# A change to a kernel

A Trainium2 kernel in raw Bass. Each change is traced through the code before it is run; then its result is given, and at the end why.

## The inputs

From the reference program:

~~~python
kernel_name = 'mk_adj_preln_d1_adj_r2_99bdff'
_drawn_inputs = setup_inputs
def setup_inputs(seed: int=0):
    np.random.seed(seed)
    _w = jnp.asarray
    def _rec_inputs():
        import jax
        import jax.numpy as jnp
        _gk = jax.random.key(seed)
        x = 7.22e-05 + 1 * jax.random.normal(jax.random.fold_in(_gk, 1), (16, 512, 512), jnp.float32)
        _a = jax.random.bernoulli(jax.random.fold_in(_gk, 2), 0.00390625, (16, 512, 512))
        _a = jnp.logical_or(_a, jnp.swapaxes(_a, -1, -2))
        _a = jnp.logical_or(_a, jnp.eye(512, dtype=bool))
        adj = _a.astype(jnp.int32)
        return (x, adj)
    x, adj = _rec_inputs()
    def _L0_gnn_setup():
        import jax, jax.numpy as jnp
        import numpy as np
        import math
        D_MODEL = 512
        N_HEADS = 16
        D_HEAD = D_MODEL // N_HEADS
        B, S = (4, 1024)
        key = jax.random.key(seed)
        ks = jax.random.split(key, 10)
        x = jax.random.normal(ks[0], (B, S, D_MODEL), dtype=jnp.float32)
        mask = jax.random.randint(ks[1], (B, S, S), 0, 2, dtype=jnp.int32)
        eye = jnp.eye(S, dtype=jnp.int32)[None]
        mask = jnp.maximum(mask, eye)
        std = 1.0 / math.sqrt(D_MODEL)
        Wq = jax.random.normal(ks[2], (D_MODEL, D_MODEL), dtype=jnp.float32) * std
        Wk = jax.random.normal(ks[3], (D_MODEL, D_MODEL), dtype=jnp.float32) * std
        Wv = jax.random.normal(ks[4], (D_MODEL, D_MODEL), dtype=jnp.float32) * std
        Wo = jax.random.normal(ks[5], (D_MODEL, D_MODEL), dtype=jnp.float32) * std
        bq = jnp.zeros((D_MODEL,), dtype=jnp.float32)
        bk = jnp.zeros((D_MODEL,), dtype=jnp.float32)
        bv = jnp.zeros((D_MODEL,), dtype=jnp.float32)
        bo = jnp.zeros((D_MODEL,), dtype=jnp.float32)
        return {'x': x, 'mask': mask, 'Wq': Wq, 'bq': bq, 'Wk': Wk, 'bk': bk, 'Wv': Wv, 'bv': bv, 'Wo': Wo, 'bo': bo}
    _L0_gnn_all = _L0_gnn_setup()
    _L0_gnn_in = {k: v for k, v in _L0_gnn_all.items() if k in ('Wq', 'bq', 'Wk', 'bk', 'Wv', 'bv', 'Wo', 'bo')}
    del _L0_gnn_all
    return {'x': x, 'adj': adj, 'L0_gnn_Wq': _L0_gnn_in['Wq'], 'L0_gnn_bq': _L0_gnn_in['bq'], 'L0_gnn_Wk': _L0_gnn_in['Wk'], 'L0_gnn_bk': _L0_gnn_in['bk'], 'L0_gnn_Wv': _L0_gnn_in['Wv'], 'L0_gnn_bv': _L0_gnn_in['bv'], 'L0_gnn_Wo': _L0_gnn_in['Wo'], 'L0_gnn_bo': _L0_gnn_in['bo']}
def setup_inputs(seed=0):
    import zlib
    import numpy as np
    out = dict(_drawn_inputs(seed))
    spreads = {'L0_gnn_bq': (0.0, 0.645),
     'L0_gnn_bk': (0.0, 0.8),
     'L0_gnn_bv': (0.0, 0.1),
     'L0_gnn_bo': (0.0, 0.1)}
    factors = {}
    for name, (base, spread) in spreads.items():
        noise = np.random.default_rng([zlib.crc32(name.encode()), seed]).standard_normal(out[name].shape)
        drawn = base * np.exp(spread * noise) if base else spread * noise
        out[name] = jnp.asarray(drawn.astype(out[name].dtype))
    for name, factor in factors.items():
        out[name] = (out[name] * factor).astype(out[name].dtype)
    return out
~~~

## The kernel

This version passes the check below.

~~~python
from contextlib import ExitStack
import concourse.bass as bass
from concourse import mybir
ALU = mybir.AluOpType
ACT = mybir.ActivationFunctionType
F32 = mybir.dt.float32
F32R = mybir.dt.float32r
BF16 = mybir.dt.bfloat16
I32 = mybir.dt.int32
P = 128
HEADS = 16
GROUP = 4
NT = 4
SLOTS = 64
S1_AT, S2_AT = 35, 60
ADJ_AT = (17, 24, 30, 36)
BIAS_AT = (24, 30, 36, 46)
MASKED = -2.0 ** 100
LN_EPS = 1e-5
STACK = 96
P_RING = 8
VECTOR_MASKED = (0, 1, 2, 4, 5, 6)
TILES = ([("o", t) for t in range(4)]
         + [("q", 0), ("k", 0), ("v", 0), ("q", 1), ("k", 1), ("v", 1), ("q", 2), ("k", 2),
            ("v", 2), ("v", 3), ("q", 3), ("k", 3)])
FIRST_TILES = [None, ("v", 0), ("v", 1), ("v", 2), ("q", 0), ("k", 0), ("v", 3), ("q", 1), ("k", 1), None, ("q", 2),
               ("k", 2), None, None, ("q", 3), ("k", 3)]
QKV_TILES = [x for x in TILES if x[0] != "o"]
FIRST_QKV_TILES = [x for x in FIRST_TILES if x]
QK_ORDER = [x for x in TILES if x[0] in "qk"]
TURNS = {1: [("h", 0, 0)], 5: [("h", 1, 0)], 8: [("c", 1, -1)], 10: [("h", 2, 0)], 13: [("h", 3, 0)],
         24: [("c", 2, -1)], 40: [("c", 3, -1)], 53: [("m", 0, 0)], 56: [("c", 0, 0)], 61: [("m", 1, 0)]}
RING = []
for _u in range(SLOTS):
    _c = [x for x in TURNS.get(_u, ()) if x[0] == "c"]
    RING += _c + [("s", _u)] + [x for x in TURNS.get(_u, ()) if x not in _c]
LAST_OUT_AT = {20: (0, 0), 24: (0, 1), 37: (0, 2), 38: (0, 3), 39: (1, 0), 40: (1, 1), 41: (1, 2), 42: (1, 3), 50: (2, 0),
               52: (2, 1), 54: (2, 2), 56: (2, 3)}
O_HI_AT = {16: 0, 31: 1, 47: 2, 63: 3}
O_LO_AT = {17: 0, 32: 1, 48: 2, 63: 3}
C_AT = {4: (1, -1), 20: (2, -1), 36: (3, -1), 52: (0, 0)}
def attention_block(nc, x, adj, Wq, bq, Wk, bk, Wv, bv, Wo, bo, out):
    B, S, D = x.shape
    DH = D // HEADS
    SCALE = float(DH) ** -0.5
    assert S == NT * P and D == NT * P and DH * GROUP == P
    x_rows = x.rearrange("b (t p) d -> (b t) p d", p=P)
    adj_rows = adj.rearrange("b (t p) d -> (b t) p d", p=P)
    out_rows = out.rearrange("b (t p) d -> (b t) p d", p=P)
    with ExitStack() as ctx:
        def sb(name, shape, dt):
            return ctx.enter_context(nc.sbuf_tensor(name, shape, dt))
        def sem(name):
            return ctx.enter_context(nc.semaphore(name))
        w_hi = {n: sb(f"w{n}_hi", [P, NT, D], F32R) for n in "qkvo"}
        w_lo = {n: sb(f"w{n}_lo", [P, NT, D], F32R) for n in "qkvo"}
        hT_hi = sb("hT_hi", [P, NT, S], F32R)
        hT_lo = sb("hT_lo", [P, NT, S], F32R)
        q_stack = sb("q_stack", [STACK + 2, NT, GROUP, S], F32R)
        k_stack = sb("k_stack", [STACK + 2, NT, GROUP, S], F32R)
        v_sb = sb("v_sb", [P, 2, NT, D], F32)
        oT_hi = sb("oT_hi", [P, NT, S], F32R)
        oT_lo = sb("oT_lo", [P, NT, S], F32R)
        x_tile = sb("x_tile", [P, 2, D], F32)
        adj_tile = sb("adj_tile", [P, S], I32)
        bias_q = sb("bias_q", [P, NT, S], BF16)
        bias_k = sb("bias_k", [P, NT, S], BF16)
        probs = sb("probs", [P, P_RING, S], F32)
        part_hi = sb("part_hi", [P, 2, S], F32R)
        part_lo = sb("part_lo", [P, 2, S], F32R)
        y_tile = sb("y_tile", [P, 2, D], F32)
        cols = sb("cols", [P, 3 * NT + 1], F32)
        bq_col, bk_col, bv_col = (cols[:, NT * i:NT * i + NT] for i in range(3))
        minus_half = cols[:, 3 * NT:3 * NT + 1]
        bo_row = sb("bo_row", [P, D], F32)
        ident = sb("ident", [P, P], F32)
        ident_b = ident[:].bitcast(BF16).rearrange("p (q two) -> p q two", two=2)[:, :, 1]
        stats = sb("stats", [P, 6], F32)
        mean_var = sb("mean_var", [P, 2, 2], F32)
        rstd = sb("rstd", [P, 2, 1], F32)
        neg_max = sb("neg_max", [P, 2, 16], F32)
        exp_sum = sb("exp_sum", [P, 16], F32)
        c_all = sb("c_all", [P, 16], F32)
        c_parts = sb("c_parts", [P, 2, 16], F32R)
        c_rows = sb("c_rows", [32, P], F32R)
        ps1 = ctx.enter_context(nc.psum_tensor("ps1", [P, 3, S], F32))
        ps2 = ctx.enter_context(nc.psum_tensor("ps2", [P, 2, S], F32))
        psP = ctx.enter_context(nc.psum_tensor("psP", [P, 2, S], F32))
        psO = ctx.enter_context(nc.psum_tensor("psO", [P, S], F32))
        w_in = {n: sem(f"w{n}_in") for n in "qko"}
        wv_in = [sem(f"wv_in{t}") for t in range(NT)]
        cols_in, cols_turned, cols_done = sem("cols_in"), sem("cols_turned"), sem("cols_done")
        bo_in, ones_done = sem("bo_in"), sem("ones_done")
        w_hi_done = {n: sem(f"w{n}_hi_done") for n in "qkvo"}
        w_lo_done = {n: sem(f"w{n}_lo_done") for n in "qkvo"}
        first_x_in = [sem("first_x_in2"), sem("first_x_in3")]
        last_y_in = [sem("last_y_in2"), sem("last_y_in3")]
        ident_done = sem("ident_done")
        x_in = [sem("x_in0"), sem("x_in1")]
        adj_in = sem("adj_in")
        y_in = [sem("y_in0"), sem("y_in1")]
        y_out = [sem("y_out0"), sem("y_out1")]
        stack_in = {"q": sem("q_stack_in"), "k": sem("k_stack_in")}
        c_in = sem("c_in")
        stats_done, aggr_done = sem("stats_done"), sem("aggr_done")
        var_done, rstd_done, norm_done = sem("var_done"), sem("rstd_done"), sem("norm_done")
        h_turned, h_hi_done, h_lo_done = sem("h_turned"), sem("h_hi_done"), sem("h_lo_done")
        bias_done = sem("bias_done")
        m_turned, m_done = sem("m_turned"), sem("m_done")
        qkv_done, out_done = sem("qkv_done"), sem("out_done")
        qk_hi_done, qk_lo_done = sem("qk_hi_done"), sem("qk_lo_done")
        v_done = sem("v_done")
        scores1, masked_max, exp1_done = sem("scores1"), sem("masked_max"), sem("exp1_done")
        ln_done, c_sum_done, c_hi_done, c_lo_done = sem("ln_done"), sem("c_sum_done"), sem("c_hi_done"), sem("c_lo_done")
        c_turned, c_rows_done = sem("c_turned"), sem("c_rows_done")
        scores2, exp2_done = sem("scores2"), sem("exp2_done")
        probs_masked = sem("probs_masked")
        pv_done, o_hi_done, o_lo_done = sem("pv_done"), sem("o_hi_done"), sem("o_lo_done")
        y_plus_bo, y_done = sem("y_plus_bo"), sem("y_done")
        w_staged = {"q": probs[:, 0:4, :], "k": probs[:, 4:8, :], "v": v_sb[:, 1, :, :], "o": probs[:, 0:4, :]}
        LAST = B - 1
        last_turn_bank = RING.index(("c", 3, -1)) % 3
        last_out = [psP[:, 0, :], psP[:, 1, :]] + [ps1[:, i, :] for i in range(3) if i != last_turn_bank]
        def x_view(b, t):
            return (y_tile if b == 0 and t >= 2 else x_tile)[:, t % 2, :]
        def x_landed(b, t):
            if b == 0:
                return (first_x_in[t - 2] if t >= 2 else x_in[t]), 16
            return x_in[t % 2], 16 * (2 * b + t // 2)
        def y_view(b, t):
            return (x_tile if b == LAST and t >= 2 else y_tile)[:, t % 2, :]
        def tile_at(k, T):
            if k == 0:
                return FIRST_TILES[T] and FIRST_TILES[T] + (0,)
            kind, n = TILES[T]
            b = k - 2 if kind == "o" else k
            return (kind, n, b) if have(b) and (kind != "o" or b != LAST) else None
        def qkv_before(b, kind, n):
            return 12 * b + (QKV_TILES if b else FIRST_QKV_TILES).index((kind, n))
        def have(b):
            return 0 <= b < B
        def due(count):
            return max(count, 0)
        def pass1(k, u):
            return (k, u - S1_AT) if u >= S1_AT else (k - 1, u + SLOTS - S1_AT)
        def bank1(item):
            return ps1[:, RING.index(item) % 3, :]
        def pass2(k, u):
            return (k, u - S2_AT) if u >= S2_AT else (k - 1, u + SLOTS - S2_AT)
        def masked_before(n):
            return n // 8 * len(VECTOR_MASKED) + sum(i < n % 8 for i in VECTOR_MASKED)
        MASKED_ALL = masked_before(SLOTS)
        def load_stack(queue, b, i):
            if not have(b):
                return
            kind, g = QK_ORDER[i]
            stack = q_stack if kind == "q" else k_stack
            lo_row = 64 if kind == "q" else 32
            queue.wait_ge(scores2, due(64 * (b - 1) + 16 * (g + 1)))
            queue.wait_ge(qk_hi_done, due(8 * b + i + 1))
            hi_rows = [r for r in (0, 32, 64) if r != lo_row]
            for j in range(GROUP):
                queue.dma_start(stack[hi_rows[0]:hi_rows[0] + 32, g, j, :].bitcast(F32),
                             part_hi[32 * j:32 * j + 32, i % 2, :].bitcast(F32)).then_inc(stack_in[kind], 16)
            queue.wait_ge(qk_lo_done, due(8 * b + i + 1))
            for j in range(GROUP):
                queue.dma_start(stack[lo_row:lo_row + 32, g, j, :].bitcast(F32),
                             part_lo[32 * j:32 * j + 32, i % 2, :].bitcast(F32)).then_inc(stack_in[kind], 16)
            for j in range(GROUP):
                queue.dma_start(stack[hi_rows[1]:hi_rows[1] + 32, g, j, :].bitcast(F32),
                             part_hi[32 * j:32 * j + 32, i % 2, :].bitcast(F32)).then_inc(stack_in[kind], 16)
        def blocks(step, first):
            for k in range(first, B + 2):
                step(k, k % 2)
        block = ctx.enter_context(nc.Block())
        @block.sync
        def _(sp):
            def load_x(b, t):
                if have(b):
                    row = 4 * b + t
                    sp.wait_ge(h_turned, due(4 * b + t - 1) if b else 0)
                    sp.dma_start(x_view(b, t), x_rows[bass.ds(row, 1)].rearrange("a p d -> (a p) d")
                                 ).then_inc(x_landed(b, t)[0], 16)
            def load_adj(b, t):
                if have(b):
                    row = 4 * b + t
                    sp.wait_ge(bias_done, due(4 * b + t))
                    sp.dma_start(adj_tile[:], adj_rows[bass.ds(row, 1)].rearrange("a p d -> (a p) d")
                                 ).then_inc(adj_in, 16)
            def load_y(b, t):
                if have(b):
                    row = 4 * b + t
                    if b == LAST and t >= 2:
                        sp.wait_ge(h_turned, 4 * B)
                    else:
                        sp.wait_ge(y_out[t % 2], due(16 * (2 * b + t // 2)))
                    if b == 0 and t < 2:
                        sp.wait_ge(h_turned, 4)
                    sp.dma_start(y_view(b, t), x_rows[bass.ds(row, 1)].rearrange("a p d -> (a p) d")
                                 ).then_inc(last_y_in[t - 2] if b == LAST and t >= 2 else y_in[t % 2], 16)
            def store_y(b, t):
                if have(b):
                    row = 4 * b + t
                    sp.wait_ge(y_done, due(4 * b + t + 1))
                    sp.dma_start(out_rows[bass.ds(row, 1)].rearrange("a p d -> (a p) d"), y_view(b, t)
                                 ).then_inc(y_out[t % 2], 16)
            def load_weight(n, w):
                if n == "o":
                    sp.wait_ge(w_lo_done["q"], 1)
                sp.dma_start(w_staged[n], w.rearrange("(t p) d -> p t d", p=P)).then_inc(w_in[n], 16)
            def step(k, parity):
                for u in range(SLOTS):
                    if u == 1 and k > 0: load_x(k, 2)
                    if u == 5 and k > 0: load_x(k, 3)
                    if u == 12 and k > 0: load_x(k + 1, 0)
                    if u == 15 and k > 0: load_x(k + 1, 1)
                    if u in ADJ_AT and (k or u != ADJ_AT[0]): load_adj(k, ADJ_AT.index(u))
                    if u < 20 and u % 4 == 1 and u >= 5: store_y(k - 2, (u - 5) // 4)
                    if u in (7, 11) and k - 2 != LAST: load_y(k - 2, (u + 1) // 4)
                    if u in (44, 46): load_y(k - 1, (u - 44) // 2)
                    if u in (48, 50) and k - 1 == LAST: load_y(LAST, (u - 44) // 2)
                    if u % 4 == 1:
                        done = tile_at(k, u // 4 - 1) if u >= 4 else tile_at(k - 1, 15)
                        if done and done[0] in "qk" and done != ("k", 0, 0):
                            load_stack(sp, done[2], QK_ORDER.index(done[:2]))
            load_x(0, 0)
            load_x(0, 1)
            for t in range(NT):
                sp.dma_start(w_staged["v"][:, t, :], Wv.rearrange("(t p) d -> p t d", p=P)[:, t, :]).then_inc(wv_in[t], 16)
            load_x(0, 2)
            load_x(0, 3)
            for i, vector in enumerate((bq, bk, bv)):
                sp.dma_start(c_rows[NT * i:NT * i + NT, :].bitcast(F32), vector.rearrange("(t p) -> t p", p=P)).then_inc(cols_in, 16)
            load_weight("q", Wq)
            load_weight("k", Wk)
            sp.dma_start(bo_row[:], bo.rearrange("(a d) -> a d", a=1).to_broadcast([P, D])).then_inc(bo_in, 16)
            load_adj(0, 0)
            load_x(1, 0)
            load_x(1, 1)
            load_weight("o", Wo)
            blocks(step, first=0)
            for s in y_out:
                sp.wait_ge(s, 16 * 2 * B)
        @block.gpsimd
        def _(pool):
            nc.gpsimd.memset(ident[:], 0.0).then_inc(ident_done, 1)
            nc.gpsimd.memset(minus_half, -0.5).then_inc(ident_done, 1)
            pool.wait_ge(ident_done, 2)
            nc.gpsimd.affine_select(out=ident[:], in_=ident[:], compare_op=ALU.not_equal, fill=1.0, base=0,
                                    pattern=[[-1, P]], channel_multiplier=1).then_inc(ident_done, 1)
            def form_rstd(b, t):
                if have(b):
                    pool.wait_ge(aggr_done, due(4 * b + t + 1))
                    nc.gpsimd.tensor_scalar(mean_var[:, t % 2, 1:2], mean_var[:, t % 2, 1:2], LN_EPS, None, ALU.add
                                            ).then_inc(var_done, 1)
                    pool.wait_ge(var_done, due(4 * b + t + 1))
                    nc.gpsimd.tensor_tensor(rstd[:, t % 2, :], mean_var[:, t % 2, 1:2], minus_half, ALU.pow
                                            ).then_inc(rstd_done, 1)
            def add_bo(b, t):
                if have(b):
                    if b == LAST and t >= 2:
                        pool.wait_ge(last_y_in[t - 2], 16)
                    else:
                        pool.wait_ge(y_in[t % 2], due(16 * (2 * b + t // 2 + 1)))
                    nc.gpsimd.tensor_tensor(y_view(b, t), y_view(b, t), bo_row[:], ALU.add
                                            ).then_inc(y_plus_bo, 1)
            def step(k, parity):
                if k > 0:
                    form_rstd(k, 2)
                    if k - 2 != LAST:
                        add_bo(k - 2, 2)
                    form_rstd(k, 3)
                    if k - 2 != LAST:
                        add_bo(k - 2, 3)
                for t in range(2):
                    form_rstd(k + 1, t)
                for t in range(NT if k - 1 == LAST else 2):
                    add_bo(k - 1, t)
            for t in range(NT):
                form_rstd(0, t)
            pool.wait_ge(bo_in, 16)
            blocks(step, first=0)
        @block.scalar
        def _(act):
            def wait_stack_loaded(k, i):
                kind, n = QK_ORDER[i]
                if have(k):
                    act.wait_ge(stack_in[kind], due(192 * (4 * k + n + 1)))
            def load_c(b, g):
                if have(b):
                    act.wait_ge(c_rows_done, due(4 * b + g + 1))
                    for part in range(2):
                        act.dma_start(q_stack[STACK + part:STACK + part + 1, g, :, :].rearrange("a j (t q) -> a (j t) q", q=P).bitcast(F32),
                                      c_rows[16 * part:16 * part + 16, :].bitcast(F32)).then_inc(c_in, 16)
            nc.scalar.preload_act_table_set("natural_log_exp_and_others")
            def split_weight(n):
                act.wait_ge(w_in[n], 16)
                nc.scalar.activation(w_hi[n][:], w_staged[n], ACT.Identity).then_inc(w_hi_done[n], 1)
            def split_wv(t):
                act.wait_ge(wv_in[t], 16)
                nc.scalar.activation(w_hi["v"][:, t, :], w_staged["v"][:, t, :], ACT.Identity).then_inc(w_hi_done["v"], 1)
            def step(k, parity):
                for u in range(SLOTS):
                    if k == 0:
                        if u in (0, 2):
                            split_wv(u)
                            split_wv(u + 1)
                        if u == 3:
                            act.wait_ge(cols_turned, 1)
                            nc.scalar.activation(cols[:, 0:3 * NT], ps2[:, 0, 0:3 * NT], ACT.Identity).then_inc(cols_done, 1)
                        if u == 9: split_weight("q")
                        if u == 14: split_weight("k")
                        if u == 16:
                            act.wait_ge(cols_done, 1)
                        if u == 25: split_weight("o")
                        if u == 59:
                            act.wait_ge(w_lo_done["k"], 1)
                            act.wait_ge(w_lo_done["o"], 1)
                    b, n = pass1(k, u - 1) if u else pass1(k - 1, SLOTS - 1)
                    if have(b):
                        g, qt, j = n // 16, n % 16 // 4, n % 4
                        col = 4 * j + qt
                        act.wait_ge(masked_max, due(64 * b + n + 1))
                        if n % 16 == 0:
                            act.wait_ge(ln_done, due(4 * b + g))
                        item = bank1(("s", (u - 1) % SLOTS))
                        nc.scalar.activation(item, item, ACT.Exp, scale=-1.0,
                                             bias=neg_max[:, g % 2, col:col + 1],
                                             accum_out=exp_sum[:, col:col + 1]).then_inc(exp1_done, 1)
                        if n % 16 == 15:
                            act.wait_ge(exp1_done, due(64 * b + n + 1))
                            act.wait_ge(c_lo_done, due(4 * b + g))
                            nc.scalar.activation(c_all[:], exp_sum[:], ACT.Ln).then_inc(ln_done, 1)
                    if u in O_HI_AT and have(k - 1):
                        g = O_HI_AT[u]
                        act.wait_ge(pv_done, due(16 * (k - 1) + 4 * g + 4))
                        if g == 0:
                            act.wait_ge(out_done, due(4 * (k - 1)))
                        nc.scalar.activation(oT_hi[:, g, :], psO[:], ACT.Identity, bias=bv_col[:, g:g + 1]).then_inc(o_hi_done, 1)
                    if u % 4 == 0:
                        T = (u // 4 - 1) % 16
                        kind, n, b = tile_at(k if u else k - 1, T) or (None, None, None)
                        if kind in ("q", "k"):
                            i = QK_ORDER.index((kind, n))
                            act.wait_ge(qkv_done, due(qkv_before(b, kind, n) + 1))
                            wait_stack_loaded(*((b, i - 2) if i >= 2 else (b - 1, i + 6)))
                            bias = (bq_col if kind == "q" else bk_col)[:, n:n + 1]
                            nc.scalar.activation(part_hi[:, i % 2, :], psP[:, T % 2, :], ACT.Identity, bias=bias).then_inc(qk_hi_done, 1)
                            if (kind, n, b) == ("k", 0, 0):
                                load_stack(act, 0, QK_ORDER.index(("k", 0)))
                        elif kind == "v":
                            act.wait_ge(qkv_done, due(qkv_before(b, kind, n) + 1))
                            act.wait_ge(pv_done, due(16 * (b - 1)))
                            nc.scalar.activation(v_sb[:, parity, n, :], psP[:, T % 2, :], ACT.Identity).then_inc(v_done, 1)
                    b, n = pass2(k, u)
                    if have(b):
                        if n % 4 == 0:
                            act.wait_ge(pv_done, due(16 * b + n // 4 - 1))
                        act.wait_ge(scores2, due(64 * b + n + 1))
                        nc.scalar.activation(probs[:, n % P_RING, :], ps2[:, n % 2, :], ACT.Exp, scale=SCALE
                                             ).then_inc(exp2_done, 1)
                    for kind, n, rel in TURNS.get(u - 1, ()):
                        if kind == "c":
                            load_c(k + rel, n)
                    for kind, n, rel in TURNS.get(u, ()):
                        if kind == "h" and have(k):
                            act.wait_ge(h_turned, due(4 * k + n + 1))
                            if n == 0:
                                act.wait_ge(qkv_done, due(12 * k))
                            nc.scalar.activation(hT_hi[:, :, P * n:P * n + P], bank1((kind, n, rel)).rearrange("p (t q) -> p t q", q=P),
                                                 ACT.Relu).then_inc(h_hi_done, 1)
                        if kind == "m" and have(k):
                            act.wait_ge(m_turned, due(2 * k + n + 1))
                            act.wait_ge(scores2, due(64 * (k - 1) + 48 + 8 * n + 8))
                            act.wait_ge(probs_masked, due(MASKED_ALL * (k - 1) + masked_before(48 + 8 * n + 8)))
                            nc.scalar.activation(bias_k[:, 2 * n:2 * n + 2, :], bank1((kind, n, rel)).bitcast(BF16).rearrange("p (t q) -> p t q", q=S),
                                                 ACT.Identity).then_inc(m_done, 1)
            blocks(step, first=0)
        @block.vector
        def _(dve):
            def wait_stack_loaded(k, i):
                kind, n = QK_ORDER[i]
                if have(k):
                    dve.wait_ge(stack_in[kind], due(192 * (4 * k + n + 1)))
            def ln_stats(b, t):
                if have(b):
                    dve.wait_ge(*x_landed(b, t))
                    dve.wait_ge(aggr_done, due(4 * b + t))
                    nc.vector.bn_stats(stats[:], x_view(b, t)).then_inc(stats_done, 1)
                    dve.wait_ge(norm_done, due(4 * b + t - 1))
                    dve.wait_ge(stats_done, due(4 * b + t + 1))
                    nc.vector.bn_aggr(mean_var[:, t % 2, :], stats[:]).then_inc(aggr_done, 1)
            def normalise(b, t):
                if have(b):
                    dve.wait_ge(rstd_done, due(4 * b + t + 1))
                    nc.vector.tensor_scalar(x_view(b, t), x_view(b, t), mean_var[:, t % 2, 0:1],
                                            rstd[:, t % 2, :], ALU.subtract, ALU.mult).then_inc(norm_done, 1)
            def form_bias(b, t):
                if have(b):
                    dve.wait_ge(m_turned, due(2 * b))
                    dve.wait_ge(masked_max, due(64 * (b - 1) + 48 + 4 * t + 4))
                    dve.wait_ge(adj_in, due(16 * (4 * b + t + 1)))
                    nc.vector.tensor_scalar(bias_q[:, t, :], adj_tile[:], 0.0, MASKED, ALU.is_equal, ALU.mult
                                            ).then_inc(bias_done, 1)
            def form_c(b, g):
                dve.wait_ge(ln_done, due(4 * b + g + 1))
                nc.vector.tensor_tensor(c_all[:], neg_max[:, g % 2, :], c_all[:], ALU.subtract).then_inc(c_sum_done, 1)
                dve.wait_ge(c_sum_done, due(4 * b + g + 1))
                dve.wait_ge(c_turned, due(4 * b + g))
                nc.vector.tensor_scalar(c_parts[:, 0, :], c_all[:], 1.0 / SCALE, None, ALU.mult).then_inc(c_hi_done, 1)
                dve.wait_ge(c_hi_done, due(4 * b + g + 1))
                nc.vector.scalar_tensor_tensor(out=c_parts[:, 1, :], in0=c_all[:], scalar=1.0 / SCALE,
                                               in1=c_parts[:, 0, :].bitcast(F32), op0=ALU.mult, op1=ALU.subtract
                                               ).then_inc(c_lo_done, 1)
            def take_turn(k, kind, n, rel):
                b = k + rel
                if not have(b):
                    return
                if kind == "h":
                    dve.wait_ge(h_hi_done, due(4 * b + n + 1))
                    nc.vector.scalar_tensor_tensor(
                        out=hT_lo[:, :, P * n:P * n + P], in0=bank1((kind, n, rel)).rearrange("p (t q) -> p t q", q=P), scalar=0.0,
                        in1=hT_hi[:, :, P * n:P * n + P].bitcast(F32), op0=ALU.max, op1=ALU.subtract
                    ).then_inc(h_lo_done, 1)
                elif kind == "c":
                    dve.wait_ge(c_turned, due(4 * b + n + 1))
                    dve.wait_ge(c_in, due(32 * (4 * b + n)))
                    nc.vector.tensor_copy(c_rows[:], bank1((kind, n, rel))[0:32, 0:P]).then_inc(c_rows_done, 1)
            def split_weight(n):
                dve.wait_ge(w_hi_done[n], 1)
                nc.vector.tensor_tensor(w_lo[n][:], w_staged[n], w_hi[n][:].bitcast(F32), ALU.subtract).then_inc(w_lo_done[n], 1)
            def split_wv(t):
                dve.wait_ge(w_hi_done["v"], t + 1)
                nc.vector.tensor_tensor(w_lo["v"][:, t, :], w_staged["v"][:, t, :], w_hi["v"][:, t, :].bitcast(F32), ALU.subtract
                                        ).then_inc(w_lo_done["v"], 1)
            def step(k, parity):
                for u in range(SLOTS):
                    if k == 0:
                        if u in (1, 3):
                            split_wv(u - 1)
                            split_wv(u)
                        if u == 3:
                            ln_stats(0, 2)
                            ln_stats(0, 3)
                        if u == 7:
                            normalise(0, 2)
                            normalise(0, 3)
                        if u in (18, 22, 27, 31):
                            nc.vector.memset(k_stack[STACK:STACK + 2, (18, 22, 27, 31).index(u)].bitcast(F32), 1.0).then_inc(ones_done, 1)
                        if u == 12: split_weight("q")
                        if u == 15: split_weight("k")
                        if u == 26: split_weight("o")
                        if u == 16:
                            dve.wait_ge(cols_done, 1)
                    for kind, n, rel in TURNS.get(u, ()):
                        if kind == "c":
                            take_turn(k, kind, n, rel)
                    b, n = pass1(k, u)
                    if have(b):
                        g, qt, j = n // 16, n % 16 // 4, n % 4
                        col = 4 * j + qt
                        if g == 0 and j == 0:
                            dve.wait_ge(bias_done, due(4 * b + qt + 1))
                        dve.wait_ge(scores1, due(64 * b + n + 1))
                        nc.vector.tensor_tensor_reduce(bank1(("s", u)), bank1(("s", u)), bias_q[:, qt, :], -SCALE, 3.0e38,
                                                       ALU.add, ALU.min, neg_max[:, g % 2, col:col + 1]
                                                       ).then_inc(masked_max, 1)
                    b, n = pass2(k, u - 1) if u else pass2(k - 1, SLOTS - 1)
                    if have(b) and n % 8 in VECTOR_MASKED:
                        dve.wait_ge(exp2_done, due(64 * b + n + 1))
                        nc.vector.scalar_tensor_tensor(out=probs[:, n % P_RING, :], in0=bias_k[:, n % 16 // 4, :], scalar=-MASKED,
                                                       in1=probs[:, n % P_RING, :], op0=ALU.add, op1=ALU.min
                                                       ).then_inc(probs_masked, 1)
                    if u in C_AT:
                        g, rel = C_AT[u]
                        if have(k + rel):
                            form_c(k + rel, g)
                    for kind, n, rel in TURNS.get(u - 1, ()):
                        if kind != "c":
                            take_turn(k, kind, n, rel)
                    if u in O_LO_AT and have(k - 1):
                        g = O_LO_AT[u]
                        dve.wait_ge(o_hi_done, due(4 * (k - 1) + g + 1))
                        nc.vector.scalar_tensor_tensor(out=oT_lo[:, g, :], in0=psO[:], scalar=bv_col[:, g:g + 1],
                                                       in1=oT_hi[:, g, :].bitcast(F32), op0=ALU.add, op1=ALU.subtract
                                                ).then_inc(o_lo_done, 1)
                    if u % 4 == 1:
                        T = (u // 4 - 1) % 16
                        done = tile_at(k if u >= 4 else k - 1, T)
                        if k - 2 == LAST and T < NT:
                            done = ("o", T, LAST)
                        kind, n, b = done or (None, None, None)
                        if kind == "o":
                            dve.wait_ge(out_done, due(4 * b + n + 1))
                            dve.wait_ge(y_plus_bo, due(4 * b + n + 1))
                            nc.vector.tensor_tensor(y_view(b, n), last_out[n] if b == LAST else psP[:, T % 2, :], y_view(b, n), ALU.add
                                                    ).then_inc(y_done, 1)
                        elif kind in ("q", "k"):
                            i = QK_ORDER.index((kind, n))
                            dve.wait_ge(qk_hi_done, due(8 * b + i + 1))
                            bias = (bq_col if kind == "q" else bk_col)[:, n:n + 1]
                            wait_stack_loaded(*((b, i - 2) if i >= 2 else (b - 1, i + 6)))
                            nc.vector.scalar_tensor_tensor(out=part_lo[:, i % 2, :], in0=psP[:, T % 2, :], scalar=bias,
                                                           in1=part_hi[:, i % 2, :].bitcast(F32), op0=ALU.add, op1=ALU.subtract
                                                           ).then_inc(qk_lo_done, 1)
                    if u in BIAS_AT: form_bias(k, BIAS_AT.index(u))
                    if k > 0:
                        if u == 4: ln_stats(k, 2)
                        if u == 7: normalise(k, 2)
                        if u == 9: ln_stats(k, 3)
                        if u == 12: normalise(k, 3)
                    if u == 40: ln_stats(k + 1, 0)
                    if u == 42: ln_stats(k + 1, 1)
                    if u == 46: normalise(k + 1, 0)
                    if u == 50: normalise(k + 1, 1)
            ln_stats(0, 0)
            ln_stats(0, 1)
            normalise(0, 0)
            normalise(0, 1)
            blocks(step, first=0)
        @block.tensor
        def _(pe):
            def wait_tile_out(k, T):
                while tile_at(k, T) is None:
                    k, T = (k, T - 2) if T >= 2 else (k - 1, T + 14)
                    if k < 0:
                        return
                kind, n, b = tile_at(k, T)
                if kind == "o":
                    pe.wait_ge(y_done, due(4 * b + n + 1))
                elif kind == "v":
                    pe.wait_ge(v_done, due(4 * b + n + 1))
                else:
                    i = QK_ORDER.index((kind, n))
                    pe.wait_ge(qk_hi_done, due(8 * b + i + 1))
                    pe.wait_ge(qk_lo_done, due(8 * b + i + 1))
            def wait_bank1(k, item):
                at = RING.index(item)
                before = [(k, i) for i in reversed(range(at))] + [(k - 1, i) for i in reversed(range(at, len(RING)))]
                for kb, i in before:
                    if i % 3 != at % 3:
                        continue
                    if RING[i][0] == "s":
                        b, n = pass1(kb, RING[i][1])
                        if have(b):
                            pe.wait_ge(exp1_done, due(64 * b + n + 1))
                            return
                        continue
                    kind, n, rel = RING[i]
                    b = kb + rel
                    if not have(b):
                        continue
                    if kind == "h":
                        pe.wait_ge(h_hi_done, due(4 * b + n + 1))
                        pe.wait_ge(h_lo_done, due(4 * b + n + 1))
                    elif kind == "m":
                        pe.wait_ge(m_done, due(2 * b + n + 1))
                    else:
                        pe.wait_ge(c_rows_done, due(4 * b + n + 1))
                    return
            def three_products(acc, w_h, w_l, m_h, m_l, kt):
                nc.tensor.matmul(acc, w_h, m_h, start=(kt == 0), stop=False)
                nc.tensor.matmul(acc, w_h, m_l, start=False, stop=False)
                return nc.tensor.matmul(acc, w_l, m_h, start=False, stop=(kt == NT - 1))
            def project(k, u):
                T, kt = u // 4, u % 4
                if tile_at(k, T) is None:
                    return
                kind, n, b = tile_at(k, T)
                if kt == 0:
                    wait_tile_out(*((k, T - 2) if T >= 2 else (k - 1, T + 14)))
                    if T == 0:
                        pe.wait_ge(o_hi_done, due(4 * b + 4))
                        pe.wait_ge(o_lo_done, due(4 * b + 4))
                    if T == 4 or k == 0 and kind == "v":
                        pe.wait_ge(h_hi_done, due(4 * b + (4 if T == 4 else n + 1)))
                        pe.wait_ge(h_lo_done, due(4 * b + (4 if T == 4 else n + 1)))
                    if k == 0 and n == 0 and kind in "qk" or b == 0 and T == 0:
                        pe.wait_ge(w_lo_done[kind], 1)
                if k == 0 and n == 0 and kind == "v":
                    pe.wait_ge(w_lo_done["v"], kt + 1)
                acc = psP[:, T % 2, :]
                rows = slice(P * n, P * n + P)
                if kind in "qk":
                    last = three_products(acc, w_hi[kind][:, kt, rows], w_lo[kind][:, kt, rows],
                                          hT_hi[:, kt, :], hT_lo[:, kt, :], kt)
                elif kind == "v":
                    last = three_products(acc, hT_hi[:, kt, rows], hT_lo[:, kt, rows],
                                          w_hi["v"][:, kt, :], w_lo["v"][:, kt, :], kt)
                else:
                    last = three_products(acc, oT_hi[:, kt, rows], oT_lo[:, kt, rows],
                                          w_hi["o"][:, kt, :], w_lo["o"][:, kt, :], kt)
                if kt == NT - 1:
                    last.then_inc(out_done if kind == "o" else qkv_done, 1)
            def turn(k, kind, n, rel):
                b = k + rel
                if not have(b):
                    return
                bank = bank1((kind, n, rel))
                wait_bank1(k, (kind, n, rel))
                if kind == "h":
                    pe.wait_ge(norm_done, due(4 * b + n + 1))
                    for t in range(NT):
                        last = nc.tensor.transpose(bank[:, P * t:P * t + P], x_view(b, n)[:, P * t:P * t + P], ident[:])
                    last.then_inc(h_turned, 1)
                elif kind == "m":
                    pe.wait_ge(bias_done, due(4 * b + 4))
                    for i in range(2 * NT):
                        key_tile, t = 2 * n + i // NT, i % NT
                        last = nc.tensor.transpose(bank[:, 64 * i:64 * i + 64].bitcast(BF16),
                                                   bias_q[:, t, P * key_tile:P * key_tile + P], ident_b)
                    last.then_inc(m_turned, 1)
                else:
                    pe.wait_ge(c_lo_done, due(4 * b + n + 1))
                    nc.tensor.transpose(bank[0:32, 0:P], c_parts[:].rearrange("p a n -> p (a n)").bitcast(F32), ident[:]
                                        ).then_inc(c_turned, 1)
            def project_last(g, n):
                pe.wait_ge(o_hi_done, 4 * LAST + g + 1)
                pe.wait_ge(o_lo_done, 4 * LAST + g + 1)
                if g == 0 and n < 2:
                    pe.wait_ge(y_done, 4 * LAST - 1 + n)
                elif g == 0:
                    pe.wait_ge(exp1_done, 64 * B)
                rows = slice(P * n, P * n + P)
                last = three_products(last_out[n], oT_hi[:, g, rows], oT_lo[:, g, rows], w_hi["o"][:, g, :], w_lo["o"][:, g, :], g)
                if g == NT - 1:
                    last.then_inc(out_done, 1)
            def step(k, parity):
                for u in range(SLOTS):
                    if k == B and u in LAST_OUT_AT:
                        project_last(*LAST_OUT_AT[u])
                    if k == B + 1 and u < NT:
                        project_last(NT - 1, u)
                    if k == 0 and u == 2:
                        pe.wait_ge(cols_in, 48)
                        nc.tensor.transpose(ps2[:, 0, 0:3 * NT], c_rows[0:3 * NT, :].bitcast(F32), ident[0:3 * NT, 0:3 * NT]
                                            ).then_inc(cols_turned, 1)
                    for kind, n, rel in TURNS.get(u, ()):
                        if kind == "c":
                            turn(k, kind, n, rel)
                    b, n = pass1(k, u)
                    if have(b):
                        g, qt, j = n // 16, n % 16 // 4, n % 4
                        if n % 16 == 0:
                            pe.wait_ge(stack_in["q"], due(192 * (4 * b + g + 1)))
                            pe.wait_ge(stack_in["k"], due(192 * (4 * b + g + 1)))
                        wait_bank1(k, ("s", u))
                        nc.tensor.matmul(bank1(("s", u)), q_stack[0:STACK, g, j, P * qt:P * qt + P],
                                         k_stack[0:STACK, g, j, :], start=True, stop=True).then_inc(scores1, 1)
                    b, n = pass2(k, u)
                    if have(b):
                        g, kt, j = n // 16, n % 16 // 4, n % 4
                        if n % 16 == 0:
                            pe.wait_ge(c_in, due(32 * (4 * b + g + 1)))
                        if b == 0 and n == 0:
                            pe.wait_ge(ones_done, 4)
                            pe.wait_ge(cols_done, 1)
                        if g == 0 and j == 0:
                            pe.wait_ge(m_done, due(2 * b + kt // 2 + 1))
                        pe.wait_ge(exp2_done, due(64 * b + n - 1))
                        last = nc.tensor.matmul(ps2[:, n % 2, :], k_stack[:, g, j, P * kt:P * kt + P], q_stack[:, g, j, :],
                                                start=True, stop=(n % 8 in VECTOR_MASKED))
                        if n % 8 not in VECTOR_MASKED:
                            last = nc.tensor.matmul(ps2[:, n % 2, :], ident_b[:], bias_k[:, kt, :], start=False, stop=True)
                        last.then_inc(scores2, 1)
                    project(k, u)
                    if u % 4 == 2 and have(k - 1):
                        b, n = k - 1, u // 4
                        g, kt = n // 4, n % 4
                        if kt == 0:
                            pe.wait_ge(o_hi_done, due(4 * b + g))
                            pe.wait_ge(o_lo_done, due(4 * b + g))
                        if g == 0:
                            pe.wait_ge(v_done, due(4 * b + kt + 1))
                        pe.wait_ge(exp2_done, due(64 * b + 4 * n + 4))
                        pe.wait_ge(probs_masked, due(MASKED_ALL * b + masked_before(4 * n + 4)))
                        for j in range(GROUP):
                            at = DH * (GROUP * g + j)
                            last = nc.tensor.matmul(psO[32 * j:32 * j + 32, :], v_sb[:, 1 - parity, kt, at:at + DH],
                                                    probs[:, (4 * n + j) % P_RING, :], start=(kt == 0), stop=(kt == NT - 1))
                        last.then_inc(pv_done, 1)
                    for kind, n, rel in TURNS.get(u, ()):
                        if kind != "c":
                            turn(k, kind, n, rel)
            pe.wait_ge(ident_done, 3)
            blocks(step, first=0)
_INS = ['x', 'adj', 'L0_gnn_Wq', 'L0_gnn_bq', 'L0_gnn_Wk', 'L0_gnn_bk', 'L0_gnn_Wv', 'L0_gnn_bv', 'L0_gnn_Wo', 'L0_gnn_bo']
def kernel(**inputs):
    import numpy as _np
    import concourse.bacc as _bacc
    from concourse import mybir as _mybir
    from concourse.bass_utils import run_bass_kernel_spmd as _run
    nc = _bacc.Bacc("TRN2", target_bir_lowering=False, num_devices=1, dynamic_dma_scratch_size=256)
    arrays, args = {}, []
    for name in _INS:
        a = _np.ascontiguousarray(inputs[name])
        arrays[f"in_{name}_dram"] = a
        args.append(nc.dram_tensor(f"in_{name}_dram", a.shape, _mybir.dt.from_np(a.dtype), kind="ExternalInput").ap())
    out = nc.dram_tensor("out_0_dram", inputs["x"].shape, _mybir.dt.float32, kind="ExternalOutput").ap()
    attention_block(nc, *args, out)
    r = _run(nc, [arrays], core_ids=[0])
    return r.results[0]["out_0_dram"]
~~~

## The check

Each version is built for the chip and then run in the instruction-level simulator with its race detector on. The run must end, and the outputs must be finite and agree with the reference within bounds. A version can fail by a data race, a semaphore race, a deadlock, NaN or inf, wrong values, a read of memory that it has not written, or a refusal by the build. The simulator fills memory that was never written with NaN and refuses most reads of bytes that still belong to an earlier tile.

## Change 1, to the kernel above

~~~diff
--- before.py
+++ after.py
@@ -150,25 +150,26 @@
         def masked_before(n):
             return n // 8 * len(VECTOR_MASKED) + sum(i < n % 8 for i in VECTOR_MASKED)
         MASKED_ALL = masked_before(SLOTS)
-        def load_stack(queue, b, i):
+        def load_stack(queue, b, i, pieces=("hi0", "lo", "hi1")):
             if not have(b):
                 return
             kind, g = QK_ORDER[i]
             stack = q_stack if kind == "q" else k_stack
             lo_row = 64 if kind == "q" else 32
+            hi_rows = [r for r in (0, 32, 64) if r != lo_row]
             queue.wait_ge(scores2, due(64 * (b - 1) + 16 * (g + 1)))
-            queue.wait_ge(qk_hi_done, due(8 * b + i + 1))
-            hi_rows = [r for r in (0, 32, 64) if r != lo_row]
-            for j in range(GROUP):
-                queue.dma_start(stack[hi_rows[0]:hi_rows[0] + 32, g, j, :].bitcast(F32),
-                             part_hi[32 * j:32 * j + 32, i % 2, :].bitcast(F32)).then_inc(stack_in[kind], 16)
-            queue.wait_ge(qk_lo_done, due(8 * b + i + 1))
-            for j in range(GROUP):
-                queue.dma_start(stack[lo_row:lo_row + 32, g, j, :].bitcast(F32),
-                             part_lo[32 * j:32 * j + 32, i % 2, :].bitcast(F32)).then_inc(stack_in[kind], 16)
-            for j in range(GROUP):
-                queue.dma_start(stack[hi_rows[1]:hi_rows[1] + 32, g, j, :].bitcast(F32),
-                             part_hi[32 * j:32 * j + 32, i % 2, :].bitcast(F32)).then_inc(stack_in[kind], 16)
+            for piece in pieces:
+                if piece == "lo":
+                    queue.wait_ge(qk_lo_done, due(8 * b + i + 1))
+                    row, part = lo_row, part_lo
+                else:
+                    queue.wait_ge(qk_hi_done, due(8 * b + i + 1))
+                    row, part = hi_rows[int(piece[2])], part_hi
+                for j in range(GROUP):
+                    queue.dma_start(stack[row:row + 32, g, j, :].bitcast(F32),
+                                    part[32 * j:32 * j + 32, i % 2, :].bitcast(F32)).then_inc(stack_in[kind], 16)
+        def halves(b, g):
+            return [slice(0, S // 2), slice(S // 2, S)] if (b, g) == (LAST, NT - 1) else [slice(0, S)]
         def blocks(step, first):
             for k in range(first, B + 2):
                 step(k, k % 2)
@@ -223,6 +224,8 @@
                         done = tile_at(k, u // 4 - 1) if u >= 4 else tile_at(k - 1, 15)
                         if done and done[0] in "qk" and done != ("k", 0, 0):
                             load_stack(sp, done[2], QK_ORDER.index(done[:2]))
+                        if done == ("k", 0, 0):
+                            load_stack(sp, 0, QK_ORDER.index(("k", 0)), ("lo",))
             load_x(0, 0)
             load_x(0, 1)
             for t in range(NT):
@@ -258,6 +261,8 @@
                                             ).then_inc(rstd_done, 1)
             def add_bo(b, t):
                 if have(b):
+                    if b == LAST:
+                        pool.wait_ge(c_lo_done, 4 * B)
                     if b == LAST and t >= 2:
                         pool.wait_ge(last_y_in[t - 2], 16)
                     else:
@@ -276,8 +281,18 @@
                     form_rstd(k + 1, t)
                 for t in range(NT if k - 1 == LAST else 2):
                     add_bo(k - 1, t)
+            def set_ones(g):
+                pool.wait_ge(ones_done, due(g))
+                nc.gpsimd.memset(k_stack[STACK:STACK + 2, g].bitcast(F32), 1.0).then_inc(ones_done, 1)
+            pool.wait_ge(ident_done, 3)
+            set_ones(0)
+            pool.wait_ge(ones_done, 1)
             for t in range(NT):
                 form_rstd(0, t)
+            pool.wait_ge(rstd_done, 4)
+            for g in range(1, NT):
+                set_ones(g)
+            pool.wait_ge(ones_done, NT)
             pool.wait_ge(bo_in, 16)
             blocks(step, first=0)
         @block.scalar
@@ -312,7 +327,7 @@
                         if u == 14: split_weight("k")
                         if u == 16:
                             act.wait_ge(cols_done, 1)
-                        if u == 25: split_weight("o")
+                        if u == 30: split_weight("o")
                         if u == 59:
                             act.wait_ge(w_lo_done["k"], 1)
                             act.wait_ge(w_lo_done["o"], 1)
@@ -336,7 +351,9 @@
                         act.wait_ge(pv_done, due(16 * (k - 1) + 4 * g + 4))
                         if g == 0:
                             act.wait_ge(out_done, due(4 * (k - 1)))
-                        nc.scalar.activation(oT_hi[:, g, :], psO[:], ACT.Identity, bias=bv_col[:, g:g + 1]).then_inc(o_hi_done, 1)
+                        for i, half in enumerate(halves(k - 1, g)):
+                            act.wait_ge(o_lo_done, due(4 * (k - 1) + g + i))
+                            nc.scalar.activation(oT_hi[:, g, half], psO[:, half], ACT.Identity, bias=bv_col[:, g:g + 1]).then_inc(o_hi_done, 1)
                     if u % 4 == 0:
                         T = (u // 4 - 1) % 16
                         kind, n, b = tile_at(k if u else k - 1, T) or (None, None, None)
@@ -347,11 +364,13 @@
                             bias = (bq_col if kind == "q" else bk_col)[:, n:n + 1]
                             nc.scalar.activation(part_hi[:, i % 2, :], psP[:, T % 2, :], ACT.Identity, bias=bias).then_inc(qk_hi_done, 1)
                             if (kind, n, b) == ("k", 0, 0):
-                                load_stack(act, 0, QK_ORDER.index(("k", 0)))
+                                load_stack(act, 0, QK_ORDER.index(("k", 0)), ("hi0",))
                         elif kind == "v":
                             act.wait_ge(qkv_done, due(qkv_before(b, kind, n) + 1))
                             act.wait_ge(pv_done, due(16 * (b - 1)))
                             nc.scalar.activation(v_sb[:, parity, n, :], psP[:, T % 2, :], ACT.Identity).then_inc(v_done, 1)
+                            if (n, b) == (3, 0):
+                                load_stack(act, 0, QK_ORDER.index(("k", 0)), ("hi1",))
                     b, n = pass2(k, u)
                     if have(b):
                         if n % 4 == 0:
@@ -445,11 +464,9 @@
                         if u == 7:
                             normalise(0, 2)
                             normalise(0, 3)
-                        if u in (18, 22, 27, 31):
-                            nc.vector.memset(k_stack[STACK:STACK + 2, (18, 22, 27, 31).index(u)].bitcast(F32), 1.0).then_inc(ones_done, 1)
                         if u == 12: split_weight("q")
                         if u == 15: split_weight("k")
-                        if u == 26: split_weight("o")
+                        if u == 31: split_weight("o")
                         if u == 16:
                             dve.wait_ge(cols_done, 1)
                     for kind, n, rel in TURNS.get(u, ()):
@@ -480,10 +497,11 @@
                             take_turn(k, kind, n, rel)
                     if u in O_LO_AT and have(k - 1):
                         g = O_LO_AT[u]
-                        dve.wait_ge(o_hi_done, due(4 * (k - 1) + g + 1))
-                        nc.vector.scalar_tensor_tensor(out=oT_lo[:, g, :], in0=psO[:], scalar=bv_col[:, g:g + 1],
-                                                       in1=oT_hi[:, g, :].bitcast(F32), op0=ALU.add, op1=ALU.subtract
-                                                ).then_inc(o_lo_done, 1)
+                        for i, half in enumerate(halves(k - 1, g)):
+                            dve.wait_ge(o_hi_done, due(4 * (k - 1) + g + 1 + i))
+                            nc.vector.scalar_tensor_tensor(out=oT_lo[:, g, half], in0=psO[:, half], scalar=bv_col[:, g:g + 1],
+                                                           in1=oT_hi[:, g, half].bitcast(F32), op0=ALU.add, op1=ALU.subtract
+                                                           ).then_inc(o_lo_done, 1)
                     if u % 4 == 1:
                         T = (u // 4 - 1) % 16
                         done = tile_at(k if u >= 4 else k - 1, T)
@@ -615,8 +633,9 @@
                     nc.tensor.transpose(bank[0:32, 0:P], c_parts[:].rearrange("p a n -> p (a n)").bitcast(F32), ident[:]
                                         ).then_inc(c_turned, 1)
             def project_last(g, n):
-                pe.wait_ge(o_hi_done, 4 * LAST + g + 1)
-                pe.wait_ge(o_lo_done, 4 * LAST + g + 1)
+                half = (g == NT - 1 and n >= 2)
+                pe.wait_ge(o_hi_done, 4 * LAST + g + 1 + half)
+                pe.wait_ge(o_lo_done, 4 * LAST + g + 1 + half)
                 if g == 0 and n < 2:
                     pe.wait_ge(y_done, 4 * LAST - 1 + n)
                 elif g == 0:
~~~

### Trace

1. The hunks in order.
- `load_stack` takes `pieces`: k/q_stack rows, part_hi, part_lo, `stack_in`.
- `halves` is new: two column ranges for (LAST, 3), otherwise one.
- SP issues piece "lo" for ("k",0,0).
- `add_bo` on Pool waits `c_lo_done` for LAST.
- Pool writes the ones rows, partitions 96:98 of `k_stack`, with `ones_done`.
- ACT splits Wo at u=30 instead of 25.
- ACT writes oT_hi in halves, with a wait on `o_lo_done`.
- ACT issues "hi0" after k0 and "hi1" after v3.
- DVE loses the four memsets and splits Wo at u=31.
- DVE writes oT_lo in halves.
- `project_last` waits one higher for g=3, n>=2.

2. Default `load_stack` with i=0, kind q: lo_row=64, so hi_rows=[0,32]. The pieces hi0, lo, hi1 go to rows 0, 64, 32. For k: lo_row=32, hi_rows=[0,64], and the pieces go to 0, 32, 64. `int(piece[2])` gives 0 or 1. There are twelve DMAs of 16, which make 192 as before. The default path is the old one, plus a repeated wait that already holds.

3. The k0 pieces in block 0. FIRST_TILES[5] is k0, so ACT reaches it at u=24 and SP and DVE at u=25. FIRST_TILES[6] is v3, so ACT takes it at u=28. ACT issues 4 DMAs at u=24 and 4 at u=28, and SP issues 4 at u=25: 12*16=192. Each piece is issued exactly once, since `(n, b) == (3, 0)` holds for one tile and SP's full load excludes `("k", 0, 0)`. Both hi pieces wait `qk_hi_done` >= 2, which follows the ACT write of part_hi[:,1]. The lo piece waits `qk_lo_done` >= 2, the DVE write of part_lo[:,1].

4. Can k1's increments on `stack_in["k"]` fill a wait at 192 while hi1 is still out? SP's load of k1 has i=3 and waits `qk_hi_done` >= 4. The fourth increment comes from ACT at u=36, after `wait_stack_loaded(0, 1)`, which waits `stack_in["k"]` >= 192. No k1 DMA can start before all twelve k0 DMAs have landed, so 192 has one meaning. The Trainium skill's DMA page says that only a full count shows landed data when transfers are in flight together; here the full sum is what is awaited.

5. Is part_hi[:,1] overwritten while the late hi1 reads it? The next writer of slot 1 is k1 at ACT u=36, behind the same 192. q1 at u=32 writes slot 0 and waits `stack_in["q"]` >= 192 from q0. DVE's k1 write to part_lo[:,1] also waits 192. ACT issues hi1 at u=28, ahead of its own wait at u=36, so there is no self-deadlock.

6. SP's new wait at u=25: can it block something that DVE needs first? DVE's k0 lo at u=25 needs `qk_hi_done` 2 and, through `wait_stack_loaded(-1, 7)`, nothing. `form_bias(0,0)` at u=24 uses adj tile 0, loaded before the loop. SP's `load_adj(0,1)` at u=24 waits `bias_done` 1, which is that form_bias. Adj tile 1 is consumed at DVE u=30. No cycle appears.

7. ACT formerly waited `qk_lo_done` inside the k0 load. Does an access rest on that? The psP banks are guarded by PE's `wait_tile_out`, which waits both hi and lo. Reuse of part_hi is covered in step 5. It closes.

8. Ones rows. Pool memsets [2, 4, 512] fp32 in SBUF at start partition 96: an SBUF memset, legal on GpSimd, with the same bitcast the DVE form used. `set_ones(0)` waits 0, later ones wait 1, 2, 3, and the total is 4. Between them stand form_rstd(0,0..3), whose `aggr_done` 3 and 4 come from DVE u=3; DVE needs only rstd 1 and 2 before that, and Pool supplies those after `set_ones(0)`. The wait `rstd_done` 4 is met by Pool's own work. The reader is pass 2 at k=0, u=60, with `ones_done` >= 4. Pass 1 reads `0:STACK`, partitions 0..95, and the loads write those same rows, so the memsets overlap neither.

9. Did `ones_done` from DVE order anything else for PE? ps2 bank 0, first written by the column transpose, is freed by `cols_done`. bias_k has `m_done`, q_stack's extra rows have `c_in`, and the stack rows were waited for in pass 1. Nothing hangs on the removed DVE increments.

10. The Wo split moves to u=30/31. Its staging is probs[:,0:4], whose next writer is pass 2 at u=60, and ACT at u=59 waits `w_lo_done["o"]` >= 1. DVE at u=31 waits `w_hi_done`. PE uses Wo from k=2, T=0, with its wait. It closes.

11. `add_bo` for LAST waits `c_lo_done` 4*B = 64. form_c runs four times per batch; LAST's g=3 runs at k=B, u=36, so 64 is reached. Pool gets there in step k=B after `add_bo(LAST-1, 2)` and 3, which serve DVE's output tiles at u=13 and u=17. DVE before u=36 reads `y_plus_bo` only up to 4*LAST=60. LAST's outputs are taken at k=B+1. PE's `project_last(0, n)` needs `y_done` 59 or 60, or `exp1_done`, none of them from LAST's add_bo. No cycle.

12. ACT's new wait for whole tiles. g=0 at k: `o_lo_done` >= 4(k-1), met by DVE u=63 of the previous block; k=1 waits 0. g=1 at u=31 needs the DVE result of u=17, g=2 at u=47 that of u=32, and g=3 at u=63 that of u=48. Each lies earlier in DVE's program, and those DVE operations wait only on earlier ACT ones.

13. Halves at k=16, g=3, LAST=15. ACT half 0 waits `o_lo_done` >= 63 and makes `o_hi_done` 64. DVE half 0 waits 64 and makes lo 64. ACT half 1 waits lo >= 64 and makes hi 65. DVE half 1 waits hi >= 65 and makes lo 65. The Trainium skill's PSUM page says that two engines reading one bank and quadrant at once collide; here the psO reads alternate strictly. Both counts end at 65 and no later block shifts its thresholds.

14. Readers. `project_last(3, 0)` and (3, 1) wait 60+3+1=64 and read columns 0:128 and 128:256, exactly half 0. n=2,3 wait 65 and read 256:512. ACT and DVE may be writing 256:512 during n=0,1, on disjoint bytes. g<3 keeps its old counts, since `half` is false. The last_out banks are not psO, so matmul writes do not meet the psO reads. Ordinary "o" projections exclude LAST.

15. Weighing: no fault was found. The riskiest new access is the late hi1 DMA out of part_hi[:,1] with increments from two queues; `wait_stack_loaded` at 192 before k1's evacuation closes it. Next comes the split psO read, closed by `act.wait_ge(o_lo_done, ... + g + i)`. The forecast is that the version passes.

Verdict before the run: it passes the check (chance of passing: 92 in 100).

### Result

The version passed the check. It also gave the right result on a Trainium2 chip.

## Why change 1 passed

A near version failed with a data race:

~~~text
RaceCondition: Serialization hazard (Pool instruction with Q7 core 0 writing SBUF partitions 96-111 then Pool instruction with Q7 core 6 writing SBUF partitions 96-111): the earlier instruction is Pool instruction #20 and engine Pool is only synchronized with Pool instructions through #19 when the current instruction issues; two Q7 cores both reading, or both writing, the same 16 SBUF partitions at the same time can corrupt data and hang the Pool engine (seen on trn2 hardware). Make the Pool engine wait for the earlier instruction's completion before it issues the current one.
Earlier instruction:
[cut]
~~~

From that version to this one:

~~~diff
--- before.py
+++ after.py
@@ -293,4 +293,5 @@
             for g in range(1, NT):
                 set_ones(g)
+            pool.wait_ge(ones_done, NT)
             pool.wait_ge(bo_in, 16)
             blocks(step, first=0)
~~~

The delicate place is Pool's own queue. `nc.gpsimd.memset(k_stack[STACK:STACK + 2, g]...)` starts at partition 96. Q7 cores are counted from the operand's start, so core 0 writes there. The `[P, ...]` Pool operations start at 0, so core 6 serves partitions 96 to 111. The Trainium skill's GPSIMD page says consecutive Pool instructions are no barrier between cores. The message gives the deciding rule: two cores both writing (or both reading) the same 16 partitions must be separated by a Pool wait for completion.

Every switch of core has such a wait. `pool.wait_ge(ident_done, 3)` precedes `set_ones(0)`, `pool.wait_ge(ones_done, 1)` precedes the first `form_rstd`, and `pool.wait_ge(rstd_done, 4)` precedes `set_ones(1)`. Inside `set_ones`, waits for 1, 2 and 3 cover the earlier memsets but not the fourth. `pool.wait_ge(ones_done, NT)`, a wait for 4, covers that one.

The near version lacks only this line and fails with core 0 writing 96-111, then core 6. The pair is likely `set_ones(3)` and the `tensor_scalar` of `form_rstd(1, 0)`, the first Pool operation of `blocks`, whose `aggr_done` wait says nothing about the memset. The bytes differ, but the cores share partitions.

The trace in hindsight. Step 8 decided the Pool memsets, and it checked legality, the counts 0 to 4, the waits around `form_rstd`, the reader on PE and the overlap with pass 1 and the loads. It never asked what the next Pool instruction does on the same partitions, and it did not use `pool.wait_ge(ones_done, NT)` as an order on Pool itself. The pass was therefore forecast without closing the real risk. Step 15 ranked the late hi1 DMA as riskiest, while the near version broke on the memsets. The other reasons recount correctly: twelve DMAs make 192 before k1, and the halves bring `o_hi_done` and `o_lo_done` to 65. The passing run agrees with those steps and shows no hang from the new `c_lo_done` and `o_lo_done` waits.

To carry over. When a Pool instruction starting at a nonzero partition is added among Pool instructions starting at 0, map the Q7 cores of each neighbour from its own start and find a Pool wait for completion at every switch, including after the last added one.
